# A change to a kernel

A Trainium2 kernel in Tile for eight cores. Each change is traced through the code before it is run; then its result is given, and at the end why.

## The inputs

From the reference program:

~~~python
kernel_name = 'mk_seq_postln_d1_jaxref_r8_b71119'
~~~

The reference program's inputs, by name, type and shape, before any split over the cores:

~~~text
L0_attn_x: bfloat16 [4, 512, 128]
L0_attn_Wq: bfloat16 [128, 128]
L0_attn_Wk: bfloat16 [128, 128]
L0_attn_Wv: bfloat16 [128, 128]
L0_attn_Wg: bfloat16 [128, 128]
L0_attn_Wgk1: bfloat16 [128, 16]
L0_attn_Wgk2: bfloat16 [16, 128]
L0_attn_bgk2: bfloat16 [128]
L0_attn_gamma: bfloat16 [128]
L0_attn_beta: bfloat16 [128]
L0_attn_Wout: bfloat16 [128, 128]
L0_ffn_w1_w: bfloat16 [512, 128]
L0_ffn_w1_s: bfloat16 [512]
L0_ffn_w2_w: bfloat16 [512, 128]
L0_ffn_w2_s: bfloat16 [512]
L0_ffn_h1_w: bfloat16 [512, 512]
L0_ffn_h1_s: bfloat16 [512]
L0_ffn_h2_w: bfloat16 [512, 512]
L0_ffn_h2_s: bfloat16 [512]
L0_ffn_w3_w: bfloat16 [128, 512]
L0_ffn_w3_s: bfloat16 [128]
~~~

## The kernel

This version passes the check below.

~~~python
import ml_dtypes
import numpy as np
import concourse.bass as bass
from concourse import masks, mybir
from concourse.libnrt import CoreAddress, get_dma_mask_from_physical
from concourse.replica_groups import logical_to_physical_core_id
BF = mybir.dt.bfloat16
F32 = mybir.dt.float32
ACTF = mybir.ActivationFunctionType
ALU = mybir.AluOpType
GROUP = [list(range(8))]
def input_shard_spec():
    four = ("core_a", "core_b")
    spec = {"L0_attn_x": (four, None, None)}
    for w in ("w1", "w2"):
        spec["L0_ffn_%s_w" % w] = (four, None)
        spec["L0_ffn_%s_s" % w] = (four,)
    for w in ("h1", "h2"):
        spec["L0_ffn_%s_w" % w] = (four, "hbm")
        spec["L0_ffn_%s_s" % w] = (four,)
    spec["L0_ffn_w3_w"] = (None, four)
    return spec
def _constants():
    p = np.arange(128)
    head = p // 8
    eye = np.eye(128, dtype=np.float32)
    same = (head[:, None] == head[None, :]).astype(np.float32)
    later = (p[:, None] > p[None, :]).astype(np.float32)
    cols = dict(later=later, later_eye=later + eye, same=same, center=eye - 1.0 / 128, half=eye / 2, minus_half=-eye / 2)
    offsets, parts, at = {}, [], 0
    for name, a in cols.items():
        offsets[name] = (at, at + a.shape[1])
        at += a.shape[1]
        parts.append(a)
    table = np.concatenate(parts, axis=1).astype(ml_dtypes.bfloat16)
    masks = np.concatenate([np.zeros_like(same), same], axis=0).astype(ml_dtypes.bfloat16)
    return offsets, table, masks
def kernel(tc, ins, outs):
    nc = tc.nc
    out = outs[0][:]
    I = {k.replace("L0_", ""): v[:] for k, v in ins.items()}
    offsets, table_np, masks_np = _constants()
    first = float(ml_dtypes.bfloat16(0.996 * (128e-5) ** 0.5))
    second = float(ml_dtypes.bfloat16((128e-5 - first ** 2) ** 0.5))
    eps_parts = (first / 128, second / 128)
    table_d = nc.inline_tensor(table_np, name="const_table")
    masks_d = nc.inline_tensor(masks_np, name="const_masks")
    from contextlib import ExitStack
    ENG = mybir.EngineType
    with ExitStack() as ctx:
        sb = ctx.enter_context(tc.sbuf_pool(name="sb", bufs=1))
        ps = ctx.enter_context(tc.psum_pool(name="ps", bufs=1))
        def T(shape, dt=BF, name=None):
            return sb.tile(shape, dt, name=name)
        def bank(n, shape, dt=F32, name=None):
            return ps.tile(shape, dt, name=name, tag="bank%d" % n, bufs=1)
        pe, act, dve, pool, sp_ = nc.tensor, nc.scalar, nc.vector, nc.gpsimd, nc.sync
        WCOLS = 7 * 128
        H1, H2, W1, W2, W3 = 0, 256, 512, 640, 768
        every = T([128, 8, WCOLS], name="every")
        rest = [T([64, 8, 256], BF, name="rest%d" % h) for h in range(2)]
        sched = ctx.enter_context(ExitStack())
        sched.enter_context(tc.manual_schedule(engines={ENG.PE, ENG.DVE, ENG.Activation, ENG.Pool, ENG.SP}))
        pe_half = pe.snap(pe.partition_id() % 2)
        xt = T([128, 2, 2, 128], name="xt")
        tab = T([128, table_np.shape[1]], name="tab")
        mask = T([128, 128], name="mask")
        wgk1 = T([128, 128], name="wgk1")
        wgk2 = T([128, 128], name="wgk2")
        bmat = T([128, 128], name="bmat")
        wk, wq, wv, wg, wo = (T([128, 128], name=n) for n in ("wk", "wq", "wv", "wg", "wo"))
        wsh = T([128, WCOLS], name="wsh")
        srow = T([128, WCOLS], name="srow")
        gbt = T([128, 2], name="gbt")
        s3c = T([128, 1], name="s3c")
        zero = T([128, 512], BF, name="zero")
        dve.memset(wgk2[:], 0.0)
        dve.memset(wgk1[:], 0.0)
        dve.memset(zero[:], 0.0)
        dve.memset(bmat[:], 0.0)
        eye_t = T([128, 128], name="eye_t")
        pool.dma_start(out=wgk2[0:16, :], in_=I["attn_Wgk2"])
        pool.dma_start(out=bmat[0:1, :], in_=I["attn_bgk2"].unsqueeze(0))
        masks.make_identity(nc, eye_t[:])
        eye = eye_t[:]
        def row(src, at, times):
            r = src.unsqueeze(0).unsqueeze(1).to_broadcast((128, times, 128))
            return dict(out=srow[:, at:at + times * 128].rearrange("p (t c) -> p t c", t=times), in_=r)
        act.preload_act_table_set("natural_log_exp_and_others")
        act.dma_start(out=wgk1[:, 0:16], in_=I["attn_Wgk1"])
        sp_.dma_start(out=xt[:], in_=I["attn_x"][0].rearrange("(h p b) j -> p h b j", h=2, p=128, b=2))
        sp_.dma_start(out=wk[:], in_=I["attn_Wk"])
        sp_.dma_start(out=wv[:], in_=I["attn_Wv"])
        pool.dma_start(out=wq[:], in_=I["attn_Wq"])
        sp_.dma_start(out=wsh[:, H1:H1 + 256], in_=I["ffn_h1_w"])
        sp_.dma_start(out=wsh[:, H2:H2 + 256], in_=I["ffn_h2_w"])
        act.dma_start(**row(I["ffn_h1_s"], H1, 2))
        act.dma_start(**row(I["ffn_h2_s"], H2, 2))
        sp_.dma_start(out=s3c[:], in_=I["ffn_w3_s"].unsqueeze(1))
        sp_.dma_start(out=wsh[:, W1:W1 + 128], in_=I["ffn_w1_w"])
        sp_.dma_start(out=wsh[:, W2:W2 + 128], in_=I["ffn_w2_w"])
        sp_.dma_start(out=wsh[:, W3:W3 + 128], in_=I["ffn_w3_w"])
        sp_.dma_start(out=tab[:], in_=table_d[:, :])
        sp_.dma_start(out=wg[:], in_=I["attn_Wg"])
        sp_.dma_start(**row(I["ffn_w1_s"], W1, 1))
        sp_.dma_start(**row(I["ffn_w2_s"], W2, 1))
        sp_.dma_start(out=wo[:], in_=I["attn_Wout"])
        sp_.dma_start(out=gbt[:, 0:1], in_=I["attn_gamma"].unsqueeze(1))
        sp_.dma_start(out=gbt[:, 1:2], in_=I["attn_beta"].unsqueeze(1))
        def const(name):
            a, b = offsets[name]
            return tab[:, a:b]
        nones = T([128, 256], name="nones")
        meanc = T([128, 1], name="meanc")
        eps = T([128, 1], F32, name="eps")
        xo = T([128, 260], name="xo")
        xp_ = T([128, 256], name="xp_")
        gate = T([128, 257], F32, name="gate")
        cum = T([128, 257], F32, name="cum")
        dve.memset(nones[:], -1.0)
        dve.memset(meanc[:], 1.0 / 128)
        dve.memset(eps[:], 1e-5)
        nhalf = T([128, 2], F32, name="nhalf")
        epsc = T([128, 2], name="epsc")
        for n in range(2):
            dve.memset(epsc[:, n:n + 1], eps_parts[n])
        dve.memset(nhalf[:], -0.5)
        dve.memset(xo[:, 256:260], 0.0)
        dve.memset(gate[:, 256:257], 0.0)
        dve.memset(cum[:, 0:1], 1.0)
        for h in range(2):
            dve.memset(rest[h][:, 1:8, :], 0.0)
        warm = bank(7, [128, 512], F32, "warm")
        def heat(n, cols=512):
            for _ in range(n):
                pe.matmul(warm[:, 0:cols], zero[:, 0:128], zero[:, 0:cols], start=True, stop=True)
        heat(1)
        heat(1, 256)
        H = [slice(0, 128), slice(128, 256)]
        xo_ps = bank(4, [128, 256], BF, "xo_ps")
        for b in range(2):
            src = xt[:, bass.ds(pe_half, 1), 1 - b, :].rearrange("p o j -> p (o j)")
            pe.transpose(xo_ps[:, H[b]], src, eye)
        w1T_ps = bank(5, [128, 128], BF, "w1T_ps")
        pe.transpose(w1T_ps[:], wgk1[:], eye)
        xp_ps = bank(6, [128, 256], BF, "xp_ps")
        for b in range(2):
            pe.transpose(xp_ps[:, H[b]], xt[:, 0, 1 - b, :], eye)
        heat(1, 256)
        dve.tensor_copy(xo[:, 0:256], xo_ps[:])
        wgk1T = T([128, 128], name="wgk1T")
        act.mul(wgk1T[:], w1T_ps[:], -1.0)
        act.copy(xp_[:], xp_ps[:])
        own = xo[:, 0:256]
        own_e = xo[:, 128:256]
        own_o = xo[:, 0:128]
        own_shift = xo[:, 0:258].rearrange("p (s c) -> p s c", s=2)[:, :, 0:128]
        prev = [xp_[:, h] for h in H]
        wrepk = T([128, 8, 128], name="wrepk")
        wrepq = T([128, 8, 128], name="wrepq")
        for w, wr in ((wk, wrepk), (wq, wrepq)):
            pool.tensor_copy(
                wr[:].rearrange("i k (h v) -> i k h v", v=8),
                w[:].rearrange("i (h k) -> i k h", k=8).unsqueeze(3).to_broadcast((128, 8, 16, 8)),
            )
        pid = sp_.partition_id()
        sp_.dma_start(out=mask[:], in_=masks_d[bass.ds((pid % 2) * 128, 128), :])
        w12_ps = bank(5, [128, 128], F32, "w12_ps")
        pe.matmul(w12_ps[:], wgk1T[:], wgk2[:], start=True, stop=True)
        w12 = T([128, 128], name="w12")
        dve.tensor_copy(w12[:], w12_ps[:])
        w12r = T([128, 128], name="w12r")
        dve.tensor_tensor(w12r[:], w12_ps[:], w12[:], ALU.subtract)
        y_ps = bank(3, [128, 256], F32, "y_ps")
        pe.matmul(y_ps[:], bmat[:], nones[:], start=True, stop=False)
        v_ps = bank(4, [128, 256], F32, "v_ps")
        pe.matmul(v_ps[:], wv[:], own, start=True, stop=True)
        pe.matmul(y_ps[:], w12[:], own, start=False, stop=False)
        pe.matmul(y_ps[:], w12r[:], own, start=False, stop=True)
        vv = T([128, 2, 128], name="vv")
        act.copy(vv[:].rearrange("p b t -> p (b t)"), v_ps[:])
        krO, krE = [], []
        def krep(lst, at, cols, name):
            t = bank(at, [128, 4, 128], F32, name)
            g = len(lst)
            for n in range(4):
                pe.matmul(t[:, n, :], wrepk[:, 4 * g + n, :], cols, start=True, stop=True)
            lst.append(t)
        kv_o = T([128, 8, 128], name="kv_o")
        kv_e = T([128, 8, 128], name="kv_e")
        vge = T([128, 128], name="vge")
        def kvmul(dst, src, g, v):
            dve.tensor_tensor(dst[:, 4 * g:4 * g + 4], src[g][:], v.unsqueeze(1).to_broadcast((128, 4, 128)), ALU.mult)
        krep(krO, 0, own_o, "krO")
        yp_ps = bank(5, [128, 2, 128], F32, "yp_ps")
        for b in range(2):
            pe.matmul(yp_ps[:, b, :], nones[:, 0:128], bmat[:], start=True, stop=False)
            pe.matmul(yp_ps[:, b, :], prev[b], w12[:], start=False, stop=False)
            pe.matmul(yp_ps[:, b, :], prev[b], w12r[:], start=False, stop=True)
        ypf = yp_ps[:].rearrange("p b c -> p (b c)")
        krep(krO, 1, own_o, "krO")
        krep(krE, 2, own_e, "krE")
        a_own = T([128, 256], F32, name="a_own")
        e_own = T([128, 256], F32, name="e_own")
        l_own = T([128, 256], F32, name="l_own")
        sp = T([128, 256], F32, name="sp")
        for h in H:
            act.activation(a_own[:, h], y_ps[:, h], ACTF.Abs)
        for h in H:
            act.activation(e_own[:, h], a_own[:, h], ACTF.Exp, scale=-1.0)
        for h in H:
            act.activation(l_own[:, h], e_own[:, h], ACTF.Ln, bias=1.0)
        kvmul(kv_o, krO, 0, vv[:, 0, :])
        for h in H:
            dve.scalar_tensor_tensor(sp[:, h], y_ps[:, h], 0.0, l_own[:, h], ALU.max, ALU.add)
        a_prev = T([128, 256], F32, name="a_prev")
        e_prev = T([128, 256], F32, name="e_prev")
        l_prev = T([128, 256], BF, name="l_prev")
        r_prev = T([128, 256], BF, name="r_prev")
        act.activation(a_prev[:], ypf, ACTF.Abs)
        act.activation(gate[:, H[0]], sp[:, H[0]], ACTF.Exp, scale=-1.0 / 16)
        act.activation(gate[:, H[1]], sp[:, H[1]], ACTF.Exp, scale=-1.0 / 16)
        kvmul(kv_o, krO, 1, vv[:, 0, :])
        pair = T([128, 128], F32, name="pair")
        s3f = T([128, 1], F32, name="s3f")
        s3_eye = T([128, 128], name="s3_eye")
        s3_mean = T([128, 128], name="s3_mean")
        pool.tensor_copy(s3f[:], s3c[:])
        pool.tensor_scalar(s3_eye[:], eye, s3f[:], None, ALU.mult)
        pool.tensor_tensor(vge[:], vv[:, 1, :], gate[:, 0:128], ALU.mult)
        pool.tensor_tensor(pair[:], gate[:, 0:128], gate[:, 128:256], ALU.mult)
        qr = T([128, 8, 2, 128], name="qr")
        qp = {}
        def qrep(g):
            qp[g] = bank(g % 2, [128, 2, 2, 128], F32, "qp")
            for n in range(2):
                pe.matmul(qp[g][:, n], wrepq[:, 2 * g + n, :], own_shift, start=True, stop=True)
        def qcopy(g):
            act.copy(qr[:, 2 * g:2 * g + 2].rearrange("p k b t -> p (k b t)"), qp[g][:].rearrange("p k b t -> p (k b t)"))
        def qgate(g):
            pool.tensor_tensor(
                qr[:, 2 * g:2 * g + 2, 1, :], qr[:, 2 * g:2 * g + 2, 1, :],
                gate[:, 129:257].unsqueeze(1).to_broadcast((128, 2, 128)), ALU.mult,
            )
        wog = T([128, 128], name="wog")
        wob = T([128, 128], name="wob")
        gbf = T([128, 2], F32, name="gbf")
        wt_ps = bank(4, [128, WCOLS], BF, "wt_ps")
        mine = T([128, WCOLS], name="mine")
        qrep(0)
        krep(krE, 3, own_e, "krE")
        qrep(1)
        u_ps = []
        def ustart(g):
            u_ps.append(bank((6, 2)[g], [128, 4, 128], F32, "u_ps"))
            pe.matmul(u_ps[g][:], eye, kv_o[:, 4 * g:4 * g + 4], start=True, stop=False)
        def uend(g):
            pe.matmul(u_ps[g][:], eye, kv_e[:, 4 * g:4 * g + 4], start=False, stop=True)
        ustart(0)
        for n in range(6):
            pe.transpose(wt_ps[:, n * 128:(n + 1) * 128], wsh[:, n * 128:(n + 1) * 128], eye)
        qcopy(0)
        act.activation(e_prev[:], a_prev[:], ACTF.Exp, scale=-1.0)
        act.activation(r_prev[:], ypf, ACTF.Relu)
        act.activation(l_prev[:], e_prev[:], ACTF.Ln, bias=1.0)
        qcopy(1)
        qgate(0)
        pool.tensor_scalar(s3_mean[:], nones[:, 0:128], s3f[:], 1.0 / 128, ALU.mult, ALU.mult)
        pool.tensor_copy(gbf[:], gbt[:])
        qgate(1)
        kvmul(kv_e, krE, 0, vge[:])
        kvmul(kv_e, krE, 1, vge[:])
        kvp_ps = bank(7, [128, 2, 2, 128], F32, "kvp_ps")
        for b in range(2):
            pe.matmul(kvp_ps[:, 0, b, :], prev[b], wk[:], start=True, stop=True)
            pe.matmul(kvp_ps[:, 1, b, :], prev[b], wv[:], start=True, stop=True)
        uend(0)
        dl_ps = bank(5, [128, 2, 128], F32, "dl_ps")
        for b, first in ((0, "later"), (1, "later_eye")):
            for n, part in enumerate((r_prev, l_prev)):
                pe.matmul(dl_ps[:, b, :], const(first), part[:, 0:128], start=n == 0, stop=False)
                pe.matmul(dl_ps[:, b, :], const("later"), part[:, 128:256], start=False, stop=n == 1)
        qrep(2)
        ustart(1)
        uend(1)
        q_ps = bank(3, [128, 3, 128], F32, "q_ps")
        pe.matmul(q_ps[:, 0:2, :], wq[:], own, start=True, stop=True)
        pe.matmul(q_ps[:, 2, :], wk[:], own_e, start=True, stop=True)
        w3_ps = bank(5, [128, 128], F32, "w3_ps")
        pe.matmul(w3_ps[:], wsh[:, W3:W3 + 128], s3_eye[:], start=True, stop=False)
        pe.matmul(w3_ps[:], wsh[:, W3:W3 + 128], s3_mean[:], start=False, stop=True)
        qrep(3)
        kvsb = T([128, 2, 2, 128], name="kvsb")
        act.copy(kvsb[:], kvp_ps[:])
        decay = T([128, 2, 128], F32, name="decay")
        act.activation(decay[:], dl_ps[:], ACTF.Exp, scale=-1.0 / 16)
        qcopy(2)
        qq = T([128, 3, 128], name="qq")
        act.copy(qq[:], q_ps[:])
        act.copy(mine[:, W3:W3 + 128], w3_ps[:])
        vhat = T([128, 2, 128], name="vhat")
        pool.tensor_tensor(vhat[:], kvsb[:, 1], decay[:], ALU.mult)
        qgate(2)
        qk = T([128, 128], name="qk")
        pool.tensor_tensor(qk[:], qq[:, 2, :], qq[:, 1, :], ALU.mult)
        S = T([128, 8, 128], name="S")
        prod = T([128, 8, 2, 128], name="prod")
        def scan(k):
            dve.tensor_tensor_scan(S[:, k, :], pair[:], u_ps[k // 4][:, k % 4, :], 0.0, ALU.mult, ALU.add)
        def prods(k, n):
            dve.tensor_tensor(
                prod[:, k:k + n], S[:, k:k + n].unsqueeze(2).to_broadcast((128, n, 2, 128)), qr[:, k:k + n], ALU.mult,
            )
        o_ps = bank(7, [128, 260], F32, "o_ps")
        o_shift = o_ps[:, 0:258].rearrange("p (s c) -> p s c", s=2)[:, :, 0:128]
        def sums(k, n, last=False):
            for kk in range(k, k + n):
                pe.matmul(o_shift, const("center"), prod[:, kk], start=False, stop=last and kk == k + n - 1)
        for k in range(4):
            scan(k)
        g_ps = bank(6, [128, 256], F32, "g_ps")
        pe.matmul(g_ps[:], wg[:], own, start=True, stop=True)
        a_g = T([128, 256], BF, name="a_g")
        g_sb = T([128, 256], BF, name="g_sb")
        e_g = T([128, 256], F32, name="e_g")
        l_g = T([128, 256], BF, name="l_g")
        sig = T([128, 256], F32, name="sig")
        sg = T([128, 256], BF, name="sg")
        woT = T([128, 128], name="woT")
        rr = T([128, 256], name="rr")
        a0 = T([128, 128], name="a0")
        act.copy(g_sb[:], g_ps[:])
        qcopy(3)
        act.activation(a_g[:], g_sb[:], ACTF.Abs)
        dve.tensor_tensor_scan(cum[:, 1:129], pair[:], zero[:, 0:128], 1.0, ALU.mult, ALU.add)
        send = ctx.enter_context(ExitStack())
        cc = send.enter_context(tc.collective(replica_groups=GROUP, shared_outs=[every[:]], sems=1))
        pool.tensor_tensor(cum[:, 129:257], gate[:, 128:256], cum[:, 0:128], ALU.mult)
        qgate(3)
        prods(0, 4)
        dve.tensor_tensor(mine[:, 0:W3], wt_ps[:, 0:W3], srow[:, 0:W3], ALU.mult)
        st_bd = T([128, 128], BF, name="st_bd")
        st_ps = bank(4, [128, 128], F32, "st_ps")
        woT_ps = bank(0, [128, 128], BF, "woT_ps")
        pe.transpose(woT_ps[:], wo[:], eye)
        pe.matmul(o_ps[:], eye, zero[:, 0:260], start=True, stop=False)
        sums(0, 4)
        for b in range(2):
            pe.matmul(st_ps[:], kvsb[:, 0, b, :], vhat[:, b, :], start=b == 0, stop=b == 1)
        scan(4)
        dve.tensor_tensor(st_bd[:], st_ps[:], mask[:], ALU.mult)
        scan(5)
        scan(6)
        prods(4, 2)
        scan(7)
        prods(6, 1)
        prods(7, 1)
        a0_ps = bank(3, [128, 128], F32, "a0_ps")
        pe.matmul(a0_ps[:], const("same"), qk[:], start=True, stop=True)
        r_ps = bank(1, [128, 256], F32, "r_ps")
        pe.matmul(r_ps[:], st_bd[:], qq[:, 0:2, :].rearrange("p b t -> p (b t)"), start=True, stop=True)
        (recv,) = cc.sems
        inc = cc.remote_dma_broadcast_einops(every[:], mine[:], remote_sem=recv, repeat="R p f -> S p R f")
        cc.wait_inc(recv, inc, acquire=[every[:]])
        send.close()
        act.copy(woT[:], woT_ps[:])
        act.activation(e_g[:], a_g[:], ACTF.Exp, scale=-1.0)
        act.copy(a0[:], a0_ps[:])
        act.activation(l_g[:], e_g[:], ACTF.Ln, bias=1.0)
        act.copy(rr[:], r_ps[:])
        woc_ps = bank(0, [128, 128], F32, "woc_ps")
        pe.matmul(woc_ps[:], woT[:], const("center"), start=True, stop=True)
        sg_ps = bank(5, [128, 256], F32, "sg_ps")
        pe.matmul(sg_ps[:], const("half"), a_g[:], start=True, stop=False)
        pe.matmul(sg_ps[:], const("minus_half"), g_sb[:], start=False, stop=False)
        pe.matmul(sg_ps[:], eye, l_g[:], start=False, stop=True)
        act.activation(sig[:], sg_ps[:], ACTF.Exp, scale=-1.0)
        act.activation(wob[:], woc_ps[:], ACTF.Copy, scale=gbf[:, 1:2])
        act.activation(wog[:], woc_ps[:], ACTF.Copy, scale=gbf[:, 0:1])
        cr = T([128, 256], name="cr")
        dv = T([128, 128], name="dv")
        pool.tensor_tensor(dv[:], a0[:], vv[:, 1, :], ALU.mult)
        pool.tensor_tensor(cr[:], rr[:], cum[:, 1:257], ALU.mult)
        pool.tensor_tensor(sg[:], g_sb[:], sig[:], ALU.mult)
        sums(4, 2)
        pe.matmul(o_ps[:, 128:256], const("center"), dv[:], start=False, stop=False)
        sums(6, 1)
        pe.matmul(o_ps[:, 0:256], const("center"), cr[:], start=False, stop=False)
        sums(7, 1, True)
        xc_ps = bank(6, [128, 2, 128], F32, "xc_ps")
        junk = bank(2, [128, 512], F32, "junk")
        def keep_warm(n, cols=512):
            for _ in range(n):
                pe.matmul(junk[:, 0:cols], zero[:, 0:128], zero[:, 0:cols], start=True, stop=True)
        xres = T([128, 2, 128], F32, name="xres")
        for b in range(2):
            pe.matmul(xc_ps[:, b, :], xo[:, H[b]], const("center"), start=True, stop=False)
            pe.matmul(xc_ps[:, b, :], sg[:, H[b]], wob[:], start=False, stop=True)
        sq = T([128, 256], BF, name="sq")
        act.activation(sq[:], o_ps[:, 0:256], ACTF.Square)
        m = T([128, 256], BF, name="m")
        dve.tensor_tensor(m[:], o_ps[:, 0:256], sg[:], ALU.mult)
        dve.tensor_copy(xres[:].rearrange("p b j -> p (b j)"), xc_ps[:].rearrange("p b j -> p (b j)"))
        var_ps = bank(3, [128, 2], F32, "var_ps")
        a_ps = bank(1, [128, 2, 128], F32, "a_ps")
        for b in range(2):
            pe.matmul(var_ps[:, b:b + 1], sq[:, H[b]], meanc[:], start=True, stop=True)
        for b in range(2):
            pe.matmul(a_ps[:, b, :], m[:, H[b]], wog[:], start=True, stop=True)
        lnv = T([128, 2], F32, name="lnv")
        rstd = T([128, 2], F32, name="rstd")
        act.activation(lnv[:], var_ps[:], ACTF.Ln, bias=eps[:])
        act.activation(rstd[:], lnv[:], ACTF.Exp, scale=-0.5)
        xp = T([128, 2, 128], BF, name="xp")
        xsq = T([128, 2, 128], F32, name="xsq")
        ss1 = T([128, 2], F32, name="ss1")
        ln1 = T([128, 2], F32, name="ln1")
        rs1 = T([128, 2], F32, name="rs1")
        for b in range(2):
            dve.scalar_tensor_tensor(xp[:, b, :], a_ps[:, b, :], rstd[:, b:b + 1], xres[:, b, :], ALU.mult, ALU.add)
        for b in range(2):
            act.activation(xsq[:, b, :], xp[:, b, :], ACTF.Square, scale=128.0 ** -0.5, accum_out=ss1[:, b:b + 1])
        act.activation(ln1[:], ss1[:], ACTF.Ln, bias=eps[:])
        act.activation(rs1[:], ln1[:], ACTF.Exp, scale=-0.5)
        act.preload_act_table_set("silu_and_others")
        x1 = T([128, 2, 128], BF, name="x1")
        x1T_ps = [bank(n, [128, 128], BF, "x1T_ps") for n in (5, 7)]
        x1T = T([128, 256], BF, name="x1T")
        keep_warm(6)
        for b in range(2):
            dve.tensor_scalar(x1[:, b, :], xp[:, b, :], rs1[:, b:b + 1], None, ALU.mult)
            pe.transpose(x1T_ps[b][:], x1[:, b, :], eye)
        for b in range(2):
            dve.tensor_copy(
                x1T[:].rearrange("j (h b p) -> j h b p", h=2, b=2)[:, :, 1 - b, :], x1T_ps[b][:].rearrange("j (h p) -> j h p", h=2),
            )
        def wslot(rank, at):
            return every[:, rank, at:at + 128]
        hid = [[T([128, 4, 128], name="hid%d%d" % (n, b)) for b in range(2)] for n in range(3)]
        th = T([128, 2, 4, 128], name="th")
        at1 = [[(0, 2), (3, 4)], [(5, 7), (1, 6)]]
        for b in range(2):
            for q in range(2):
                p1 = bank(at1[b][q][0], [128, 2, 128], F32, "p1")
                p2 = bank(at1[b][q][1], [128, 2, 128], F32, "p2")
                for w, p, at in ((0, p1, W1), (1, p2, W2)):
                    for n in range(2):
                        pe.matmul(p[:, n, :], wslot(2 * (2 * q + n) + w, at), x1T[:, H[b]], start=True, stop=True)
                act.activation(th[:, b, 2 * q:2 * q + 2, :], p1[:], ACTF.Silu)
                dve.tensor_tensor(hid[0][b][:, 2 * q:2 * q + 2, :], th[:, b, 2 * q:2 * q + 2, :], p2[:], ALU.mult)
        act.preload_act_table_set("gelu_and_others")
        at2 = {(1, 0): (0, 3), (1, 1): (5, 1), (2, 0): (2, 4), (2, 1): (7, 6)}
        def layer(n, b, at):
            for q in range(2):
                acc = bank(at2[n, b][q], [128, 2, 128], F32, "acc%d%d" % (n, b))
                for o in range(2):
                    ob = 2 * q + o
                    for ib in range(4):
                        pe.matmul(acc[:, o, :], wslot(2 * ob + ib // 2, at + 128 * (ib % 2)), hid[n - 1][b][:, ib, :], start=ib == 0, stop=ib == 3)
                act.activation(hid[n][b][:, 2 * q:2 * q + 2, :], acc[:], ACTF.Gelu)
        layer(1, 0, H1)
        layer(1, 1, H1)
        layer(2, 0, H2)
        layer(2, 1, H2)
        cc = send.enter_context(tc.collective(replica_groups=GROUP, shared_outs=[r[:] for r in rest], sems=2))
        ysq = T([128, 130], F32, name="ysq")
        ss2 = T([128, 2], F32, name="ss2")
        rs2 = T([128, 2], F32, name="rs2")
        fin = [T([128, 128], BF, name="fin%d" % h) for h in range(2)]
        y3 = [bank(n, [128, 130], F32, "y3") for n in (0, 5)]
        for b in range(2):
            pe.matmul(y3[b][:, 128:130], nones[:, 0:128], epsc[:], start=True, stop=True)
            pe.matmul(y3[b][:, 0:128], x1T[:, H[b]], eye, start=True, stop=False)
            for ib in range(4):
                pe.matmul(y3[b][:, 0:128], hid[2][b][:, ib, :], wslot(2 * ib, W3), start=False, stop=ib == 3)
            act.activation(ysq[:], y3[b][:], ACTF.Square, scale=128.0 ** -0.5, accum_out=ss2[:, b:b + 1])
            pool.tensor_tensor(rs2[:, b:b + 1], ss2[:, b:b + 1], nhalf[:, 0:1], ALU.pow)
            dve.tensor_scalar(fin[b][:], y3[b][:, 0:128], rs2[:, b:b + 1], None, ALU.mult)
        rows = out.rearrange("a (h p b) j -> p (a h) (b j)", h=2, p=128, b=2)
        for arm in tc.SwitchCoreId(engines=[mybir.EngineType.Pool], n=128):
            rank = arm.logical % 8
            base = arm.logical - rank
            phys = [logical_to_physical_core_id(base + r, 0) for r in range(8)]
            dst = CoreAddress.from_physical(phys[0])
            mask_of = [get_dma_mask_from_physical(c, phys[0]) for c in phys]
            if rank:
                for h in range(2):
                    for b in range(2):
                        cc.remote_dma(
                            rest[h][:, rank, b * 128:b * 128 + 128], fin[h][64 * b:64 * b + 64, :], remote_sem=cc.sems[h],
                            pid=dst.pnc, routing_id=dst.rid, dma_engine_mask=mask_of[rank],
                        )
            else:
                total = 2 * sum(bin(mk).count("1") for mk in mask_of[1:])
                cc.wait_entry_barrier(synchronizes=[r[:] for r in rest])
                for h in range(2):
                    cc.wait_inc(cc.sems[h], total, acquire=[rest[h][:]])
        send.close()
        for h in range(2):
            nc.sync.dma_start(out=rows[64 * h:64 * h + 64, 0, :].rearrange("p (b j) -> b p j", b=2), in_=fin[h][:])
        for h in range(2):
            nc.sync.dma_start(out=rows[64 * h:64 * h + 64, 1:8, :], in_=rest[h][:, 1:8, :])
        sched.close()
~~~

## The check

Each version is built for the chip and then run in the instruction-level simulator with its race detector on. The run must end, and the outputs must be finite and agree with the reference within bounds. A version can fail by a data race, a semaphore race, a deadlock, NaN or inf, wrong values, a read of memory that it has not written, or a refusal by the build. The simulator fills memory that was never written with NaN and refuses most reads of bytes that still belong to an earlier tile. Tile gives a tile its slot at its first write; tiles of one tag take their slots in the order in which the code first writes them, while other ready work may be reordered; a deadlock over slots is found when the kernel is built. The race detector takes semaphore waits and drains, with what follows from them, as order. Queue order serves between TensorE's matmuls and transposes, except in the row-tile case below; on another engine it does not order a compute instruction's write after an earlier compute instruction's read, whatever the distance. It also counts as data races, when nothing orders them, two engines on one PSUM bank and 32-partition quadrant, reads included; two matmuls from different row tiles of one tiling mode into one bank and quadrant; and two Pool instructions in which different Q7 cores both read or both write the same 16 partitions, the cores being counted from each operand's start partition. A wait on an engine's compute instruction covers its earlier compute instructions. Most reads of SBUF or PSUM bytes last written under another tensor's name are refused, padding included.

## Change 1, to the kernel above

~~~diff
--- before.py
+++ after.py
@@ -266,23 +266,20 @@
         qcopy(1)
         qgate(0)
         pool.tensor_scalar(s3_mean[:], nones[:, 0:128], s3f[:], 1.0 / 128, ALU.mult, ALU.mult)
-        pool.tensor_copy(gbf[:], gbt[:])
         qgate(1)
         kvmul(kv_e, krE, 0, vge[:])
         kvmul(kv_e, krE, 1, vge[:])
+        uend(0)
         kvp_ps = bank(7, [128, 2, 2, 128], F32, "kvp_ps")
         for b in range(2):
             pe.matmul(kvp_ps[:, 0, b, :], prev[b], wk[:], start=True, stop=True)
             pe.matmul(kvp_ps[:, 1, b, :], prev[b], wv[:], start=True, stop=True)
-        uend(0)
         dl_ps = bank(5, [128, 2, 128], F32, "dl_ps")
         for b, first in ((0, "later"), (1, "later_eye")):
             for n, part in enumerate((r_prev, l_prev)):
                 pe.matmul(dl_ps[:, b, :], const(first), part[:, 0:128], start=n == 0, stop=False)
                 pe.matmul(dl_ps[:, b, :], const("later"), part[:, 128:256], start=False, stop=n == 1)
         qrep(2)
-        ustart(1)
-        uend(1)
         q_ps = bank(3, [128, 3, 128], F32, "q_ps")
         pe.matmul(q_ps[:, 0:2, :], wq[:], own, start=True, stop=True)
         pe.matmul(q_ps[:, 2, :], wk[:], own_e, start=True, stop=True)
@@ -290,6 +287,8 @@
         pe.matmul(w3_ps[:], wsh[:, W3:W3 + 128], s3_eye[:], start=True, stop=False)
         pe.matmul(w3_ps[:], wsh[:, W3:W3 + 128], s3_mean[:], start=False, stop=True)
         qrep(3)
+        ustart(1)
+        uend(1)
         kvsb = T([128, 2, 2, 128], name="kvsb")
         act.copy(kvsb[:], kvp_ps[:])
         decay = T([128, 2, 128], F32, name="decay")
@@ -297,10 +296,10 @@
         qcopy(2)
         qq = T([128, 3, 128], name="qq")
         act.copy(qq[:], q_ps[:])
-        act.copy(mine[:, W3:W3 + 128], w3_ps[:])
         vhat = T([128, 2, 128], name="vhat")
         pool.tensor_tensor(vhat[:], kvsb[:, 1], decay[:], ALU.mult)
         qgate(2)
+        pool.tensor_copy(gbf[:], gbt[:])
         qk = T([128, 128], name="qk")
         pool.tensor_tensor(qk[:], qq[:, 2, :], qq[:, 1, :], ALU.mult)
         S = T([128, 8, 128], name="S")
@@ -330,25 +329,31 @@
         rr = T([128, 256], name="rr")
         a0 = T([128, 128], name="a0")
         act.copy(g_sb[:], g_ps[:])
-        qcopy(3)
+        act.copy(mine[:, W3:W3 + 128], w3_ps[:])
         act.activation(a_g[:], g_sb[:], ACTF.Abs)
         dve.tensor_tensor_scan(cum[:, 1:129], pair[:], zero[:, 0:128], 1.0, ALU.mult, ALU.add)
         send = ctx.enter_context(ExitStack())
         cc = send.enter_context(tc.collective(replica_groups=GROUP, shared_outs=[every[:]], sems=1))
         pool.tensor_tensor(cum[:, 129:257], gate[:, 128:256], cum[:, 0:128], ALU.mult)
+        prods(0, 4)
+        st_bd = T([128, 128], BF, name="st_bd")
+        st_ps = bank(0, [128, 128], F32, "st_ps")
+        for b in range(2):
+            pe.matmul(st_ps[:], kvsb[:, 0, b, :], vhat[:, b, :], start=b == 0, stop=b == 1)
+        dve.tensor_tensor(st_bd[:], st_ps[:], mask[:], ALU.mult)
+        dve.tensor_tensor(mine[:, 0:W3], wt_ps[:, 0:W3], srow[:, 0:W3], ALU.mult)
+        r_ps = bank(1, [128, 256], F32, "r_ps")
+        pe.matmul(r_ps[:], st_bd[:], qq[:, 0:2, :].rearrange("p b t -> p (b t)"), start=True, stop=True)
+        act.copy(rr[:], r_ps[:])
+        qcopy(3)
+        cr = T([128, 256], name="cr")
+        pool.tensor_tensor(cr[:], rr[:], cum[:, 1:257], ALU.mult)
         qgate(3)
-        prods(0, 4)
-        dve.tensor_tensor(mine[:, 0:W3], wt_ps[:, 0:W3], srow[:, 0:W3], ALU.mult)
-        st_bd = T([128, 128], BF, name="st_bd")
-        st_ps = bank(4, [128, 128], F32, "st_ps")
-        woT_ps = bank(0, [128, 128], BF, "woT_ps")
+        woT_ps = bank(4, [128, 128], BF, "woT_ps")
         pe.transpose(woT_ps[:], wo[:], eye)
         pe.matmul(o_ps[:], eye, zero[:, 0:260], start=True, stop=False)
         sums(0, 4)
-        for b in range(2):
-            pe.matmul(st_ps[:], kvsb[:, 0, b, :], vhat[:, b, :], start=b == 0, stop=b == 1)
         scan(4)
-        dve.tensor_tensor(st_bd[:], st_ps[:], mask[:], ALU.mult)
         scan(5)
         scan(6)
         prods(4, 2)
@@ -357,8 +362,6 @@
         prods(7, 1)
         a0_ps = bank(3, [128, 128], F32, "a0_ps")
         pe.matmul(a0_ps[:], const("same"), qk[:], start=True, stop=True)
-        r_ps = bank(1, [128, 256], F32, "r_ps")
-        pe.matmul(r_ps[:], st_bd[:], qq[:, 0:2, :].rearrange("p b t -> p (b t)"), start=True, stop=True)
         (recv,) = cc.sems
         inc = cc.remote_dma_broadcast_einops(every[:], mine[:], remote_sem=recv, repeat="R p f -> S p R f")
         cc.wait_inc(recv, inc, acquire=[every[:]])
@@ -367,7 +370,6 @@
         act.activation(e_g[:], a_g[:], ACTF.Exp, scale=-1.0)
         act.copy(a0[:], a0_ps[:])
         act.activation(l_g[:], e_g[:], ACTF.Ln, bias=1.0)
-        act.copy(rr[:], r_ps[:])
         woc_ps = bank(0, [128, 128], F32, "woc_ps")
         pe.matmul(woc_ps[:], woT[:], const("center"), start=True, stop=True)
         sg_ps = bank(5, [128, 256], F32, "sg_ps")
@@ -377,15 +379,13 @@
         act.activation(sig[:], sg_ps[:], ACTF.Exp, scale=-1.0)
         act.activation(wob[:], woc_ps[:], ACTF.Copy, scale=gbf[:, 1:2])
         act.activation(wog[:], woc_ps[:], ACTF.Copy, scale=gbf[:, 0:1])
-        cr = T([128, 256], name="cr")
         dv = T([128, 128], name="dv")
         pool.tensor_tensor(dv[:], a0[:], vv[:, 1, :], ALU.mult)
-        pool.tensor_tensor(cr[:], rr[:], cum[:, 1:257], ALU.mult)
         pool.tensor_tensor(sg[:], g_sb[:], sig[:], ALU.mult)
+        pe.matmul(o_ps[:, 0:256], const("center"), cr[:], start=False, stop=False)
         sums(4, 2)
+        sums(6, 1)
         pe.matmul(o_ps[:, 128:256], const("center"), dv[:], start=False, stop=False)
-        sums(6, 1)
-        pe.matmul(o_ps[:, 0:256], const("center"), cr[:], start=False, stop=False)
         sums(7, 1, True)
         xc_ps = bank(6, [128, 2, 128], F32, "xc_ps")
         junk = bank(2, [128, 512], F32, "junk")
@@ -398,9 +398,9 @@
             pe.matmul(xc_ps[:, b, :], sg[:, H[b]], wob[:], start=False, stop=True)
         sq = T([128, 256], BF, name="sq")
         act.activation(sq[:], o_ps[:, 0:256], ACTF.Square)
+        act.copy(xres[:].rearrange("p b j -> p (b j)"), xc_ps[:].rearrange("p b j -> p (b j)"))
         m = T([128, 256], BF, name="m")
         dve.tensor_tensor(m[:], o_ps[:, 0:256], sg[:], ALU.mult)
-        dve.tensor_copy(xres[:].rearrange("p b j -> p (b j)"), xc_ps[:].rearrange("p b j -> p (b j)"))
         var_ps = bank(3, [128, 2], F32, "var_ps")
         a_ps = bank(1, [128, 2, 128], F32, "a_ps")
         for b in range(2):
~~~

### Trace

1. The hunks in order.
 - Hunk 1: `uend(0)` moves ahead of the `kvp_ps` matmuls (banks 6 and 7); `ustart(1)`/`uend(1)` leave the place after `qrep(2)`; the `gbf` copy leaves its Pool place.
 - Hunk 2: `ustart(1)`/`uend(1)` (bank 2) land after `qrep(3)`.
 - Hunk 3: the ACT copy of `w3_ps` (bank 5) leaves; the `gbf` copy lands after `qgate(2)`.
 - Hunk 4: the `w3_ps` copy replaces `qcopy(3)`. `st_ps` moves from bank 4 to bank 0, `woT_ps` from bank 0 to bank 4. `st_bd`, `r_ps` (bank 1), `rr` and `cr` move up, with `qcopy(3)` now after the `rr` copy.
 - Hunks 5 to 7: the old `r_ps`, `rr` and `cr` lines go; the `cr` matmul into `o_ps` precedes `sums(4, 2)`, and the `dv` matmul follows `sums(6, 1)`.
 - Hunk 8: the `xres` copy moves from DVE to ACT.

2. `uend(0)` first: it reads `kv_e[:, 0:4]`, written by `kvmul(kv_e, krE, 0, vge[:])` on DVE. That needs `krE` group 0 and `vge`, neither of which depends on `kvp_ps`. Closed by those operands.

3. `ustart(1)` later: `u_ps[1]` is in bank 2, whose former tile is `krE` group 0, last read by that same `kvmul`. Do earlier users of `u_ps[1]` now come too soon? `scan(0..3)` use `u_ps[k // 4]` = `u_ps[0]`; the first reader of `u_ps[1]` is `scan(4)`, after `prods(0, 4)`. Closed.

4. The `w3_ps` copy goes later on ACT. Bank 5's next tile is `sg_ps`, much later on PE, and `mine` is sent after. `w3_ps` itself takes the bank after the `decay` activation reads `dl_ps`; that activation waits on nothing later. `gbf` is written on Pool before `wob` and `wog` read it. Closed.

5. Bank 0 order is now `krO` group 0, `qp[0]`, `qp[2]`, `st_ps`, `woc_ps`. `st_ps` needs `qp[2]` released, which `qcopy(2)` does ahead of `qq` on ACT, before the new block. `vhat` is on Pool before `qgate(2)`. Bank 4: `woT_ps` follows `wt_ps`, last read by the DVE product into `mine[:, 0:W3]`, which waits only for `srow`, the transposes and earlier DVE work. Both close.

6. Bank 1: who holds it when `r_ps` asks for it? `qp[g] = bank(g % 2, ...)` gives g = 1 and g = 3 bank 1. The order is `krO` group 1, `qp[1]`, `qp[3]`, `r_ps`, with `bufs=1`. `qrep(3)` writes `qp[3]` on PE before `g_ps`. Its only reader is `qcopy(3)`, an ACT copy. So `r_ps`'s first write, `pe.matmul(r_ps[:], st_bd[:], ...)`, cannot take the slot until `qcopy(3)` has read `qp[3]`.

7. Where is `qcopy(3)` on ACT? The new text reads `act.copy(rr[:], r_ps[:])` and then `qcopy(3)`. ACT is listed in `tc.manual_schedule(engines={...})`, so its written order stands as far as the printed code shows, and the Trainium skill's PSUM page gives the ScalarE queue as strict FIFO. The `rr` copy needs the `r_ps` matmul; the matmul needs bank 1; bank 1 needs `qcopy(3)`; `qcopy(3)` is behind the `rr` copy.

8. Can another slot or reader break the loop? Tag `bank1` has one buffer, and `qp[3]` and `r_ps` are separate tiles of it. Moving `qcopy(3)` ahead on ACT would contradict the manual order; reversing the tiles is impossible since `qrep(3)` precedes the `r_ps` matmul on PE. In the former text `qcopy(3)` stood right after the `g_sb` copy, long before `r_ps`, so the loop is new. It does not depend on timing.

9. The remaining places. `cr` on Pool before `qgate(3)` waits for `rr`, so Pool would be stuck behind the same loop. `cum[:, 129:257]` is written on Pool before `cr`, and `cum[:, 1:129]` by the DVE scan. The `cr` matmul into `o_ps` comes after the `start=True` matmul over 260 columns; the closing `sums(7, 1, True)` stays last. The `xres` ACT copy reads PSUM and writes fp32 SBUF, legal for ScalarE; `xc_ps` is in bank 6 and `o_ps` in bank 7, so the ACT copy and the DVE product touch different banks.

10. Only one fault is found, and it is certain on every schedule: `r_ps` waits for the bank of `qp[3]`, while the reader that frees it waits behind `r_ps`'s own reader on ACT. A slot cycle of this sort is found when the kernel is built, so the forecast is a deadlock there, before any value is computed.

Verdict before the run: it deadlocks (chance of passing: 3 in 100).

### Result

The version deadlocked.

~~~text
concourse.bass_interp.DeadlockException: Deadlock detected!
Tile r_ps_377 (needed by I-378, InstMatmult from kernel.py::346) is waiting for a slot of tag 'bank1' of pool 'ps' (bufs=1); all of that tag's slots are held by qp_325.
If the tiles on a line above must be live at the same time, raise bufs= for their tag or give some of them another tag.
Core 0, ins I-379, InstTensorCopy from kernel.py::347 deadlocked waiting for instruction I-378, InstMatmult from kernel.py::346 to complete in instruction I-379
Core 0, ins I-380, InstTensorCopy from kernel.py::239 deadlocked waiting for instruction I-379, InstTensorCopy from kernel.py::347 to start in instruction I-380
Core 0, ins I-382, InstTensorTensor from kernel.py::350 deadlocked waiting for instruction I-379, InstTensorCopy from kernel.py::347 to complete in instruction I-382
Core 0, ins I-383, InstTensorTensor from kernel.py::241 deadlocked waiting for instruction I-380, InstTensorCopy from kernel.py::239 to complete in instruction I-383
Core 0, ins I-383, InstTensorTensor from kernel.py::241 deadlocked waiting for instruction I-382, InstTensorTensor from kernel.py::350 to start in instruction I-383
Core 0, ins I-385, InstMatmult from kernel.py::353 deadlocked waiting for instruction I-378, InstMatmult from kernel.py::346 to start in instruction I-385
Core 0, ins I-386, InstMatmult from kernel.py::354 deadlocked waiting for instruction I-385, InstMatmult from kernel.py::353 to start in instruction I-386
Core 0, ins I-387, InstMatmult from kernel.py::317 deadlocked waiting for instruction I-386, InstMatmult from kernel.py::354 to start in instruction I-387
Core 0, ins I-388, InstMatmult from kernel.py::317 deadlocked waiting for instruction I-386, InstMatmult from kernel.py::354 to start in instruction I-388
Core 0, ins I-388, InstMatmult from kernel.py::317 deadlocked waiting for instruction I-387, InstMatmult from /
~~~

## Trying a fix

Step 7 found this: r_ps_377, wanted by I-378, lacks the bank1 slot held by qp_325, which is qp[3]; its reader I-380 (qcopy(3)) stands behind the rr copy I-379. The repair can put that reader ahead of r_ps; the other reordered work can stay.

~~~diff
--- before.py
+++ after.py
@@ -343,8 +343,8 @@
         dve.tensor_tensor(st_bd[:], st_ps[:], mask[:], ALU.mult)
         dve.tensor_tensor(mine[:, 0:W3], wt_ps[:, 0:W3], srow[:, 0:W3], ALU.mult)
+        qcopy(3)
         r_ps = bank(1, [128, 256], F32, "r_ps")
         pe.matmul(r_ps[:], st_bd[:], qq[:, 0:2, :].rearrange("p b t -> p (b t)"), start=True, stop=True)
         act.copy(rr[:], r_ps[:])
-        qcopy(3)
         cr = T([128, 256], name="cr")
         pool.tensor_tensor(cr[:], rr[:], cum[:, 1:257], ALU.mult)
~~~

qcopy(3) needs only qrep(3), which PE issues earlier, so bank 1 is freed before the r_ps matmul. Pool still runs cr and then qgate(3), and prods(6, 1) comes later on DVE. Bank 0 waits on qcopy(2) and bank 4 on the DVE product into mine, with no return path to either. The buffer count is unchanged. The remaining risk is a second fault that the build deadlock hid in the moved lines; none appears in the code. Chance of passing: 93 in 100.

The patched version passed the check.

The pass confirms that `qcopy(3)` ahead of the `r_ps` matmul ends the deadlock, and that no second fault was hidden in the moved lines as the check sees them; the patched version was not run on a chip. It cures the fault for the check. It gives up one part of the change, the `rr` copy ahead of `qcopy(3)` on ACT. The former place of `qcopy(3)`, after the `g_sb` copy, is another place by the code.

## Why change 1 failed

The rule comes from the code and the message: `bank1` has `bufs=1`, so `r_ps` cannot be written until `qp[3]` has been read for the last time, and that read may not stand behind a reader of `r_ps` on a manually ordered engine. In the passing kernel `qcopy(3)` stood directly after `act.copy(g_sb[:], g_ps[:])`, long before `r_ps`; that position protected the same two tiles.

On a chip. The build stops while the instructions are being ordered, so no program exists and nothing reaches a chip.

The trace in hindsight. The cause was reached as well as the outcome. Steps 6 and 7 decided it and hold, and the message confirms both. Step 9's forecast that Pool would be stuck is confirmed by I-382.

Step 7 said of the manual order only that it holds "as far as the printed code shows"; I-380 settles that doubt. The pass of the patched version supports the closings of steps 2 to 5 and 9 in the simulator, for the hunks together and not for each alone. The trace named no second fault, and none showed.

To carry over. When a reordering moves the last read of a tile in a one-buffer tag behind another instruction on the same manually ordered engine, check whether that other instruction needs the next tile of the same tag, directly or through other instructions.
